# A change to a kernel

A Trainium2 kernel in raw Bass. Each change is traced through the code before it is run; then its result is given, and at the end why.

## The inputs

From the reference program:

~~~python
kernel_name = 'mk_xattn_ffn_d1_seqx_r4_282c24'
~~~

The reference program's inputs, by name, type and shape:

~~~text
x: float32 [32, 256, 256]
ctx_1024: float32 [32, 120, 256]
L0_xattn_Wq: float32 [256, 256]
L0_xattn_Wk: float32 [256, 256]
L0_xattn_Wv: float32 [256, 256]
L0_xattn_Wp: float32 [256, 256]
L0_xattn_bp: float32 [256]
L0_ffn_norm_weight: float32 [256]
L0_ffn_router_weight: float32 [16, 256]
L0_ffn_router_bias: float32 [16]
L0_ffn_fc1_weight: float32 [16, 1024, 256]
L0_ffn_fc1_bias: float32 [16, 1024]
L0_ffn_fc2_weight: float32 [16, 256, 1024]
L0_ffn_fc2_bias: float32 [16, 256]
~~~

## The kernel

This version passes the check below. Parts that the changes do not touch are left out, as marked.

~~~python
import concourse.bass as bass
from concourse import mybir
from contextlib import ExitStack
FP32 = mybir.dt.float32
FP32R = mybir.dt.float32r
BF16 = mybir.dt.bfloat16
FP16 = mybir.dt.float16
I32 = mybir.dt.int32
U32 = mybir.dt.uint32
ALU = mybir.AluOpType
ACT = mybir.ActivationFunctionType
AX = mybir.AxisListType
P = 128
B, S, D = 32, 256, 256
M = 120
H, DH = 16, 16
KD = D // P
TB = S // P
N = B * S
NT = N // P
E = 16
F = 1024
KF = F // P
CAP = N // E
NC = 8
CT = N // NC
TC = NT // NC
GT = CAP // P
# ... lines 29 to 39 left out
FE = 2
def attention_phase(nc, ctx, sem, bank, ident, L, search_consts, x, ctxT, wq, wk, wv, wp, bp, nw, rw, rb, out, xn_table):
    def sb(name, shape, dt):
        return ctx.enter_context(nc.sbuf_tensor(name, shape, dt))
# ... lines 44 to 94 left out
    pool_const, dve_const, search_const = sem("pool_const"), sem("dve_const"), sem("search_const")
# ... lines 96 to 117 left out
    def known(b):
        return isinstance(b, int)
    def batch(i, c, off):
        b, j = 2 * i + c - off, i + (c - off) // 2
        return b, (c - off) % 2, j, not known(b) or 0 <= b < B
    def run(eng, step, first, last):
        lo = last + 2 + (last + 2) % 2
        hi = (B + first) // 2 * 2
# ... lines 126 to 130 left out
        for s in range(hi, B + last):
# ... lines 132 to 134 left out
    def _(sp):
        def load_x(b, u):
            sp.dma_start(X[u][:, :, :], x[bass.ds(b, 1), :, :].rearrange("o (t p) d -> p (o t) d", p=P)) \
                .then_inc(x_loaded[u], 16)
        def load_ctx(b, u):
            sp.dma_start(CTX[u][:, :, :], ctxT[bass.ds(b, 1), :, :].rearrange("o (k p) m -> p (o k) m", p=P)) \
# ... lines 141 to 143 left out
        for t, w, loaded in ((wk_sb, wk, wk_loaded), (wq_sb, wq, w_loaded), (wv_sb, wv, w_loaded), (wp_sb, wp, w_loaded)):
            sp.dma_start(t[:, :, :], w.rearrange("(k p) c -> p k c", p=P)).then_inc(loaded, 16)
        sp.dma_start(bp_sb[:, :], bp.rearrange("(o d) -> o d", o=1).to_broadcast([P, D])).then_inc(w_loaded, 16)
        load_x(1, 1)
        load_ctx(1, 1)
        sp.dma_start(nw_sb[:, :], nw).then_inc(w_loaded, 16)
        sp.dma_start(rw_sb[:, :, :], rw.rearrange("(k p) e -> p k e", p=P)).then_inc(w_loaded, 16)
        sp.dma_start(rb_sb[:, :], rb.rearrange("(o d) -> o d", o=1).to_broadcast([P, E])).then_inc(w_loaded, 16)
        sp.wait_ge(pool_const, NCONST)
        sp.wait_ge(dve_const, 6)
        for u in range(2):
            sp.dma_start(KX[u][MAX_ROW:P:HP, :, :, :, :].bitcast(FP32).rearrange("p n f e m -> p (n f e m)"), ones[:, :]) \
                .then_inc(ones_moved, 16)
        def hold(s, value):
            wait(sp, s, value)
            if not known(value):
                sp.sem_inc(sp_passed, 1)
        def step(i, c):
            def attended():
                b, u, j, live = batch(i, c, 0)
                if live:
# ... lines 165 to 167 left out
                    sp.dma_start(OC[:, :, :].rearrange("p g q -> p (g q)"), PVS[0:P:2, :, :]).then_inc(oc_moved, 16)
            def row_sums():
                b, u, j, live = batch(i, c, 0)
                if live:
# ... lines 172 to 174 left out
                    sp.dma_start(RC[:, :, :].rearrange("p g q -> p (g q)"), PVS[1:P:2, :, :]).then_inc(rc_moved, 16)
            def maxima():
                b, u, j, live = batch(i, c, -1)
                if live:
                    hold(nmT_ready, b + 1)
                    sp.dma_start(QX[u][MAX_ROW:P:HP, :, :].bitcast(FP32), NMT[:, :].bitcast(FP32)).then_inc(max_moved[u], 16)
            def clear_maxima():
                b, u, j, live = batch(i, c, -2)
                if live:
                    hold(score_done, HN * (b - 1))
                    if known(b) and b < 2:
                        hold(dve_const, 6)
                    sp.dma_start(QX[u][MAX_ROW:P:HP, :, :].bitcast(FP32), no_max[:, :]).then_inc(qx_moved[u], 16)
            def queries(term, part, ready):
                b, u, j, live = batch(i, c, -2)
                if live:
                    hold(ready, b + 1)
                    hold(score_done, HN * (b - 1))
                    sp.dma_start(QX[u][term:P:4, :, :].bitcast(FP32).rearrange("p (n e) q -> p n (e q)", e=HE),
                                 part[:, :, :].bitcast(FP32).rearrange("p e q -> p (e q)")).then_inc(qx_moved[u], 16)
            def keys(term, part, ready):
                b, u, j, live = batch(i, c, -2)
                if live:
                    hold(ready, b + 1)
                    hold(score_done, HN * (b - 1))
                    sp.dma_start(KX[u][term:P:4, :, :, :, :].bitcast(FP32).rearrange("p n f e m -> p n (f e m)"),
                                 part[:, :, :, :].bitcast(FP32).rearrange("p f e m -> p (f e m)")).then_inc(kx_moved[u], 16)
            def rows():
                b, u, j, live = batch(i, c, -3)
                if live and not (known(b) and b < 2):
# ... lines 205 to 207 left out
            def context():
                b, u, j, live = batch(i, c, -3)
                if live and not (known(b) and b < 2):
# ... lines 211 to 213 left out
            def store_x1():
                b, u, j, live = batch(i, c, 2)
                if live:
                    hold(x1_ready, b + 1)
                    sp.dma_start(out[bass.ds(b, 1), :, :].rearrange("o (t p) d -> p (o t) d", p=P),
                                 X1[u][:, :, :]).then_inc(x1_stored[u], 16)
            def store_xn2():
                b, u, j, live = batch(i, c, 4)
                if live:
                    hold(xn2_ready, b + 1)
                    sp.dma_start(xn_table.rearrange("(p t) d -> p t d", t=NT)[:, bass.ds(TB * b, TB), :],
# ... lines 225 to 234 left out
            rows()
# ... lines 236 to 239 left out
        run(sp, step, -3, 4)
        for u in range(2):
            sp.wait_ge(x1_stored[u], 16 * (B // 2))
            sp.wait_ge(xn2_stored[u], 16 * (B // 2))
    @block.gpsimd
    def _(pool):
# ... lines 246 to 255 left out
        def step(i, c):
# ... lines 257 to 264 left out
            def normalise(src, mv, rstd, dst, ready):
                pool.sem_inc(pool_passed, 1)
                for t in range(TB):
                    ins = pool.tensor_scalar(dst[:, t, :], src[:, t, :], mv[:, t, 0:1], rstd[:, t:t + 1],
# ... lines 269 to 283 left out
            def rows2():
                b, u, j, live = batch(i, c, 2)
                if live:
                    wait(pool, xn2T_done, b - 1)
                    wait(pool, xn2_stored[u], 16 * j)
                    pool.wait_ge(rstd2_ready, b + 1)
                    normalise(X1[u], mv2[u], rstd2[u], XN2[u], xn2_ready)
            def residual():
                b, u, j, live = batch(i, c, -1)
                if live:
                    if known(b) and b == 0:
                        pool.wait_ge(w_loaded, 16 * 7)
                    wait(pool, x1_ready, b - 1)
                    pool.tensor_tensor(XB[u][:, :, :], X[u][:, :, :],
                                       bp_sb[:, :].rearrange("p (o d) -> p o d", o=1).to_broadcast([P, TB, D]),
                                       ALU.add).then_inc(xb_ready, 1)
            deviations(-2, mv1, ve1, rstd1, 1.0, EPS, stats1_ready, ve1_ready, rstd1_ready)
            rows1()
# ... lines 302 to 310 stand in the diff
        act.activation(warm[:, :], minus_half[:, 0:1], ACT.Exp)
        def step(i, c):
            def exp(k):
                b, u, j, live = batch(i, c, 0)
                if live:
                    act.wait_ge(score_done, HN * b + k // 2 + 1)
                    wait(act, pv_done, HN * (b - 2) + k // 2 + 1)
                    act.activation(PT[u][0:M, HE * k:HE * (k + 1), :], score_bank[k % 2][0:M, :], ACT.Exp, scale=SCALE) \
                        .then_inc(exp_ready, 1)
            def keep_pv(half, ready):
                b, u, j, live = batch(i, c, 0)
                if live:
                    act.wait_ge(pv_done, HN * b + 2 * (half + 1))
                    wait(act, oc_moved, 16 * b)
                    wait(act, rc_moved, 16 * b)
                    act.activation(PVS[:, half, :], pv_bank[half][:, :], ACT.Copy).then_inc(ready, 1)
            def rows():
                b, u, j, live = batch(i, c, -2)
# ... lines 329 to 354 left out
            def keys():
                b, u, j, live = batch(i, c, -2)
                if live:
# ... lines 358 to 361 left out
                    if known(b) and b == 0:
# ... lines 363 to 366 left out
            def rows2():
                b, u, j, live = batch(i, c, 3)
                if live:
                    act.wait_ge(xn2T_done, b + 1)
                    wait(act, logit_done, b - 1)
                    if known(b) and b == 0:
# ... lines 373 to 387 left out
            rows2()
            keep_pv(1, pvs1_ready)
            rows()
# ... lines 391 to 394 left out
    def _(dve):
# ... lines 396 to 400 left out
        def step(i, c):
# ... lines 402 to 425 left out
            def rows():
# ... lines 427 to 480 left out
            rows()
# ... lines 482 to 484 left out
    def _(pe):
        pe.wait_ge(pool_const, 2)
        pe.wait_ge(wk_loaded, 16)
        def step(i, c):
            def transpose_rows(dst, src, done):
                for k in range(KD):
                    for t in range(TB):
                        ins = pe.transpose(dst[:, k * S + t * P:k * S + (t + 1) * P], src[:, t, k * P:(k + 1) * P],
                                           ident[:, :])
                ins.then_inc(done, 1)
            def keys():
                b, u, j, live = batch(i, c, -3)
                if live:
                    pe.wait_ge(ctx_loaded[u], 16 * (j + 1))
                    if known(b) and b < 3:
# ... lines 500 to 507 left out
            def rows():
                b, u, j, live = batch(i, c, -2)
                if live:
                    pe.wait_ge(xn_ready, b + 1)
                    if known(b) and b < 2:
                        wait(pe, xnT_ready, b)
                    elif known(b) and b < 6:
# ... lines 515 to 518 left out
            def queries():
                b, u, j, live = batch(i, c, -2)
                if live:
                    if known(b) and b == 0:
                        pe.wait_ge(w_loaded, 16 * 7)
                    pe.wait_ge(xnT_ready, b + 1)
                    if known(b) and b < 5:
# ... lines 526 to 533 left out
            def values():
                b, u, j, live = batch(i, c, -2)
                if live:
                    pe.wait_ge(ctx_loaded[u], 16 * (j + 1))
                    if known(b) and b < 2:
                        wait(pe, va_ready, b)
                    elif known(b) and b == 2:
# ... lines 541 to 546 left out
            def max_scores(q):
                b, u, j, live = batch(i, c, -1)
                if live:
                    t, n = q // HN, q % HN
                    if q == 0:
                        if known(b) and b == 0:
# ... lines 553 to 560 left out
            def maxima():
                b, u, j, live = batch(i, c, -1)
                if live:
                    pe.wait_ge(max_ready, NQ * (b + 1))
                    if known(b) and b + 1 >= B:
# ... lines 566 to 583 left out
            def weigh(k, off):
                b, u, j, live = batch(i, c, off)
                if live:
                    if k == 0:
                        if known(b) and b + 1 >= B:
# ... lines 589 to 592 left out
                    if k == 2:
                        if known(b) and b + 2 >= B:
# ... lines 595 to 603 left out
            def project():
                b, u, j, live = batch(i, c, 1)
                if live:
                    pe.wait_ge(oT_ready, b + 1)
                    if known(b) and b + 1 >= B:
# ... lines 609 to 616 left out
            def rows2():
                b, u, j, live = batch(i, c, 3)
                if live:
                    pe.wait_ge(xn2_ready, b + 1)
                    if known(b) and b + 4 >= B:
                        pe.wait_ge(ql_ready, B)
# ... lines 623 to 626 left out
            def router_logits():
                b, u, j, live = batch(i, c, 3)
                if live:
                    pe.wait_ge(xn2T_ready, b + 1)
                    if known(b) and b + 4 >= B:
                        pe.wait_ge(nmT_ready, B)
# ... lines 633 to 640 left out
            rows2()
# ... lines 642 to 651 left out
            rows()
# ... lines 653 to 665 left out
def search_constants(pool, consts, same_e, same_e_below, same_e16, zero_row):
    pool.memset(same_e[:, :], 0.0).then_inc(consts, 1)
    pool.memset(zero_row[:, :], 0.0).then_inc(consts, 1)
    n = 2
    for k in range(-(NC - 1), NC):
        pool.wait_ge(consts, n)
        pool.affine_select(out=same_e[:, :], in_=same_e[:, :], compare_op=ALU.not_equal, fill=1.0, base=k * E,
                           pattern=[[-1, P]], channel_multiplier=1).then_inc(consts, 1)
        n += 1
    pool.wait_ge(consts, n)
    pool.affine_select(out=same_e_below[:, :], in_=same_e[:, :], compare_op=ALU.is_gt, fill=0.0, base=0,
                       pattern=[[1, P]], channel_multiplier=-1).then_inc(consts, 1)
    pool.tensor_copy(same_e16[:, :], same_e[:, :]).then_inc(consts, 1)
def sum_experts(eng, tree, src, ready):
    for k, dst in enumerate(tree):
# ... lines 681 to 683 left out
        eng.tensor_tensor(dst[:, :, :], src[:, :, 0:w], src[:, :, w:2 * w], ALU.add).then_inc(ready, 1)
        src = dst
def routed_phase(nc, ctx, sem, bank, ident, L, search_consts, slot_table, first_ranks, xn_table, w1T, b1, w2T, b2, nw, out):
    def sb(name, shape, dt):
        return ctx.enter_context(nc.sbuf_tensor(name, shape, dt))
    def pair(name, shape, dt):
        return [sb(f"{name}{u}", shape, dt) for u in range(2)]
    same_e, same_e_below, same_e16, zero_row = search_consts
    probs = sb("probs", [P, NT, E], FP32)
    W1, W2 = sb("W1", [P, KD, F], FP32), sb("W2", [P, KF, D], FP32)
# ... lines 694 to 696 left out
    XG = pair("XG", [P, GT, D], FP32)
# ... lines 698 to 700 left out
    ones16 = sb("ones16", [P, P], FP16)
    spread = sb("spread", [P, E, NC, TC], FP16)
# ... lines 703 to 705 left out
    row_f, row_of = sb("row_f", [P, E, GT], FP32), sb("row_of", [P, E + 2, GT], I32)
    rows2 = sb("rows2", [P, 2, GT, 2 * P], FP32)
    RI = pair("RI", [P, GT], I32)
    FR, first_place = pair("FR", [P, GT, P], FP32), pair("first_place", [P, GT], FP32)
    before = sb("before", [P, GT, P], FP16)
# ... lines 711 to 717 left out
    B2 = pair("B2", [P, D], FP32)
    II, IO = pair("II", [P, GT], I32), pair("IO", [P, GT], I32)
    GK = pair("GK", [P, GT], FP32)
    XTH, XTL = pair("XTH", [P, KD, CAP], FP32R), pair("XTL", [P, KD, CAP], FP32R)
    hf4 = sb("hf4", [P, 4, CAP], FP32)
    HH, HL = pair("HH", [P, KF, CAP], FP32R), pair("HL", [P, KF, CAP], FP32R)
    Y0 = sb("Y0", [P, GT, D], FP32)
    C = pair("C", [P, GT, D], FP32)
    ranked2 = sb("ranked2", [P, 2, CT], FP32)
    cand, missed, both = (sb(n, [P, 1], U32) for n in ("cand", "missed", "both"))
    bit = [sb(f"bit{u}", [P, 1], U32) for u in range(2)]
    missed_i, cand_i = (sb(n, [P, 1], I32) for n in ("missed_i", "cand_i"))
    count16 = sb("count16", [P, 1], FP16)
    counts = sb("counts", [P, 2], FP32)
    need = sb("need", [P, 8], FP32)
    warm_gelu = sb("warm_gelu", [P, 1], FP32)
    HF = [hf4[:, n, :] for n in range(4)]
    RK = [rows2[:, u, :, :] for u in range(2)]
    picked = [picked2[:, u, :, :] for u in range(2)]
    prefix, chosen = ranked2[:, 0, :], ranked2[:, 1, :]
    first_rows = [ranked2[:, u, :].rearrange("p (r w) -> p r w", w=2 * P) for u in range(2)]
    table_rows = rows2[:, :, :, :].rearrange("p u r w -> p (u r w)").rearrange("p (j s q) -> p j s q", s=2, q=P)
    W1_1 = HH[1][:, :, :].rearrange("p f (s k c) -> p s k f c", s=2, k=KD)
    mx, rsm = gate_total, no_gate
    LT = hf4[:, 0:2, :].rearrange("p n s -> p (n s)")
    junk = hf4[:, 2:4, :].rearrange("p n s -> p (n s)")
    LP = junk.rearrange("p (j q) -> p j q", j=TC)
    eq = Y0[:, :, :].rearrange("p g d -> p (g d)")
    gt = picked2[:, :, :, :].rearrange("p u r q -> p (u r q)")
    eq_count, gt_count = (C[u][:, :, :].rearrange("p g d -> p (g d)") for u in range(2))
    taken, gates = eq_count.rearrange("p (t e) -> p t e", e=E), gt_count.rearrange("p (j q) -> p j q", j=TC)
    expl = rows2[:, 0, :, :].rearrange("p r w -> p (r w)").rearrange("p (t e) -> p t e", e=E)
    tree_at = rows2[:, 1, :, :].rearrange("p r w -> p (r w)")
    tree, start = [], 0
    for k in range(4):
        w = NT * (E >> (k + 1))
        tree.append(tree_at[:, start:start + w].rearrange("p (t e) -> p t e", t=NT))
        start += w
    xt_bank = bank[0:2]
    h_bank = bank[2:6]
    y_bank = bank[6:8]
    last_bank = [bank[0], bank[1], bank[6], bank[7]]
    logits_t, cnt_bank, first_ends_bank = bank[0:2], bank[2], bank[3]
    ends_bank, taken_bank, gates_bank = bank[4:6], bank[6:8], bank[6:8]
    lp_ready, lt_done = sem("lp_ready"), sem("lt_done")
    step_dve, bit_ready = sem("step_dve"), sem("bit_ready")
    count_ready, total_done = sem("count_ready"), sem("total_done")
# ... lines 765 to 771 stand in the diff
    gathered = [sem(f"gathered{u}") for u in range(2)]
    first_ranked = [sem(f"first_ranked{u}") for u in range(2)]
    first_gated = [sem(f"first_gated{u}") for u in range(2)]
    ranked = [sem(f"ranked{u}") for u in range(2)]
    rank_consts, spread_ready, ends_done, ends_ready = (sem(n) for n in ("rank_consts", "spread_ready", "ends_done", "ends_ready"))
    below_ready, tile_ready, row_ready = sem("below_ready"), sem("tile_ready"), sem("row_ready")
    ri_ready, place_ready, idx_ready = sem("ri_ready"), sem("place_ready"), sem("idx_ready")
    gate_picked, gate_found = sem("gate_picked"), sem("gate_found")
    taken_done, gate_step, gates_ready = sem("taken_done"), sem("gate_step"), sem("gates_ready")
    gates_t_done, table_ready = sem("gates_t_done"), sem("table_ready")
    xt_done, xth_ready, xt_ready = sem("xt_done"), sem("xth_ready"), sem("xt_ready")
    h_done, hf_ready, hh_ready, hl_ready = sem("h_done"), sem("hf_ready"), sem("hh_ready"), sem("hl_ready")
    y_done, y0_ready, c_ready = sem("y_done"), sem("y0_ready"), sem("c_ready")
    added, gk_ready = sem("added"), sem("gk_ready")
    last_done, last_ready, last_c = sem("last_done"), sem("last_ready"), sem("last_c")
    pool_passed, dve_passed = sem("pool_passed_e"), sem("dve_passed_e")
    block = ctx.enter_context(nc.Block())
    @block.sync
    def _(sp):
        def load_1(e):
            sp.wait_ge(w1l_ready, 2 * e)
            sp.dma_start(W1[:, :, :], w1T[bass.ds(e, 1), :, :].rearrange("o (k p) f -> p (o k) f", p=P)) \
                .then_inc(w1_loaded, 16)
        def load_2(e):
            sp.wait_ge(w2l_ready, e)
            sp.dma_start(W2[:, :, :], w2T[bass.ds(e, 1), :, :].rearrange("o (k p) d -> p (o k) d", p=P)) \
                .then_inc(w2_loaded, 16)
        def load_b(e, u, first=False):
            if not first:
                sp.wait_ge(y0_ready, e)
            sp.dma_start(B2[u][:, :], b2[bass.ds(e, 1), :].to_broadcast([P, D])).then_inc(b2_loaded[u], 16)
        sp.dma_start(W1[:, :, :], w1T[0:1, :, :].rearrange("o (k p) f -> p (o k) f", p=P)).then_inc(w1_loaded, 16)
        sp.dma_start(W2[:, :, :], w2T[0:1, :, :].rearrange("o (k p) d -> p (o k) d", p=P)).then_inc(w2_loaded, 16)
        sp.dma_start(NW[:, :], nw).then_inc(c_loaded, 16)
        sp.dma_start(B1[:, :], b1).then_inc(c_loaded, 16)
        load_b(0, 0, True)
        load_b(1, 1, True)
        load_1(1)
        load_2(1)
        load_1(2)
        sp.wait_ge(prefix_ready, 1)
        for e in range(FE):
# ... lines 814 to 821 stand in the diff
        load_2(3)
        load_b(3, 1)
        with sp.Fori(2, E // 2) as i:
            for u in range(2):
                load_1(2 * i + u)
                load_2(2 * i + u)
# ... lines 828 to 835 stand in the diff
            e = 2 * i + u
            pool.wait_ge(ri_ready, e - 1)
            pool.sem_inc(pool_passed, 1)
            lookup(RK[u], slot_table, RI[u], ranked[u])
        def gather(i, u):
            e = 2 * i + u
            pool.wait_ge(idx_ready, e + 1)
            pool.wait_ge(xt_done, e - 1)
            pool.sem_inc(pool_passed, 1)
            lookup(XG[u], xn_table, II[u], gathered[u])
        def add_up(i, u, first):
            e = 2 * i + u
            pool.wait_ge(c_ready, e + 1)
            if not first:
                pool.wait_ge(added, 16 * GT * e)
            pool.sem_inc(pool_passed, 1)
            for g in range(GT):
                pool.indirect_dma_start(out=out, in_=C[u][:, g, :], in_offset=None, compute_op=ALU.add,
# ... lines 854 to 859 left out
        pool.iota(p_row[:, :], pattern=[[1, P]], base=0, channel_multiplier=0,
                  allow_small_or_imprecise_dtypes=True).then_inc(rank_consts, 1)
        pool.memset(row_of[:, E:E + 2, :], 0).then_inc(rank_consts, 1)
        pool.memset(ones16[:, :], 1.0).then_inc(rank_consts, 1)
        pool.wait_ge(mx_ready, 1)
        pool.tensor_tensor(expl, L[:, :, :], mx[:, :, :].to_broadcast([P, NT, E]), ALU.subtract).then_inc(lx_ready, 1)
        pool.wait_ge(ex_ready, 1)
        sum_experts(pool, tree, expl, sum_ready)
        pool.wait_ge(w1h_ready, 2)
        pool.tensor_tensor(W1L[:, :, :], W1[:, :, :], W1H[:, :, :].bitcast(FP32), ALU.subtract).then_inc(w1l_ready, 2)
        pool.wait_ge(w2h_ready, 1)
        pool.tensor_tensor(W2L[:, :, :], W2[:, :, :], W2H[:, :, :].bitcast(FP32), ALU.subtract).then_inc(w2l_ready, 1)
        pool.wait_ge(w1h_ready, 4)
        for k in range(KD):
            pool.tensor_tensor(W1_1[:, 1, k, :, :], W1[:, k, :].rearrange("p (f c) -> p f c", c=P),
                               W1_1[:, 0, k, :, :].bitcast(FP32), ALU.subtract).then_inc(w1l_ready, 1)
        pool.wait_ge(rsm_ready, 1)
# ... lines 877 to 893 stand in the diff
        add_up(0, 0, True)
        gather(2, 0)
        ranks(3, 0)
        add_up(0, 1, False)
        gather(2, 1)
        with pool.Fori(2, E // 2 - 2) as i:
            ranks(i + 1, 1)
            add_up(i - 1, 0, False)
            gather(i + 1, 0)
            ranks(i + 2, 0)
            add_up(i - 1, 1, False)
            gather(i + 1, 1)
        ranks(E // 2 - 1, 1)
        add_up(E // 2 - 3, 0, False)
        gather(E // 2 - 1, 0)
        add_up(E // 2 - 3, 1, False)
        gather(E // 2 - 1, 1)
# ... lines 911 to 914 left out
            pool.wait_ge(last_c, g + 1)
            if g == 0:
                pool.wait_ge(added, 16 * GT * (E - 1))
            pool.indirect_dma_start(out=out, in_=C[1][:, g, :], in_offset=None, compute_op=ALU.add,
                                    out_offset=bass.IndirectOffsetOnAxis(ap=IO[1][:, g:g + 1], axis=0)).then_inc(added, 16)
        pool.wait_ge(added, 16 * GT * E)
    @block.vector
    def _(dve):
        n = [0]
        def then(ins):
            n[0] += 1
            ins.then_inc(step_dve, 1)
            dve.wait_ge(step_dve, n[0])
        def decide(turn, r):
            m = 3 * ROUNDS * turn + (base + 3 * r)
            dve.tensor_scalar(junk, LT, cand[:, :].bitcast(FP32), None, ALU.is_ge, ALU.add,
                              accum_out=count16[:, :]).then_inc(count_ready, 1)
# ... lines 932 to 943 stand in the diff
        dve.tensor_reduce(mx[:, :, 0], L[:, :, :], axis=AX.X, op=ALU.max).then_inc(mx_ready, 1)
        dve.wait_ge(lt_done, 1)
        for j in range(2):
            ins = dve.tensor_copy(LT[:, 512 * j:512 * (j + 1)], logits_t[j][:, :])
        then(ins)
        dve.tensor_scalar(junk, LT, 0.0, None, ALU.is_ge, ALU.add, accum_out=count16[:, :]).then_inc(count_ready, 1)
        dve.memset(bit[0][:, :], 1 << 30).then_inc(bit_ready, 1)
        dve.wait_ge(total_done, 1)
        then(dve.tensor_scalar(missed_i[:, :], cnt_bank[:, 0:1], GMAX, None, ALU.is_lt))
        then(dve.tensor_scalar(cand_i[:, :], missed_i[:, :], 31, 31, ALU.logical_shift_left, ALU.arith_shift_right))
        dve.wait_ge(bit_ready, 1)
        then(dve.tensor_scalar(cand[:, :], cand_i[:, :].bitcast(U32), bit[0][:, :], None, ALU.bitwise_xor))
        base = n[0]
        for r in range(31 % ROUNDS):
            decide(0, r)
        with dve.Fori(0, 31 // ROUNDS) as turn:
            for r in range(31 % ROUNDS, 31 % ROUNDS + ROUNDS):
# ... lines 961 to 964 left out
        thr = cand[:, :].bitcast(FP32)
        dve.tensor_scalar(gt, LT, thr, None, ALU.is_gt, ALU.add, accum_out=counts[:, 0:1]).then_inc(step_dve, 1)
        dve.tensor_scalar(eq, LT, thr, None, ALU.is_equal, ALU.add, accum_out=counts[:, 1:2]).then_inc(step_dve, 1)
        n[0] += 2
        dve.wait_ge(step_dve, n[0])
# ... lines 970 to 978 left out
        def spread_of(lo, hi):
            dve.tensor_tensor(spread[:, lo:hi, :, :],
                              ident[:, :].rearrange("p (c e o) -> p e c o", e=E, o=1)[:, lo:hi, :, :].to_broadcast([P, hi - lo, NC, TC]),
                              prefix[:, P - 1:CT:P].rearrange("p (a b j) -> p a b j", a=1, b=1).to_broadcast([P, hi - lo, NC, TC]),
# ... lines 983 to 985 left out
        def tiles(g):
# ... lines 987 to 998 left out
            dve.tensor_copy(row_of[:, lo:hi, :], row_f[:, lo:hi, :]).then_inc(row_ready, 1)
        def gate_values():
            dve.wait_ge(taken_done, 1)
            dve.wait_ge(probs_ready, 1)
# ... lines 1003 to 1016 left out
            dve.tensor_tensor(gates.rearrange("p j (c e) -> p c j e", e=E), probs[:, :, :].rearrange("p (c j) e -> p c j e", j=TC),
                              gate_scale[:, :, :].rearrange("p (c j) o -> p c j o", j=TC).to_broadcast([P, NC, TC, E]),
                              ALU.mult).then_inc(gates_ready, 1)
        def next_rows(e, u):
            dve.tensor_copy(RI[u][:, :], row_of[:, bass.ds(e + 2, 1), :].rearrange("p o r -> p (o r)")).then_inc(ri_ready, 1)
        def numbers(e, u, at):
            tile = tile_of[:, bass.ds(e, 1), :].rearrange("p o r -> p (o r)")
            dve.scalar_tensor_tensor(II[u][:, :], at[u][:, :], float(NT), tile, ALU.mult, ALU.add)
            dve.scalar_tensor_tensor(out_row[:, bass.ds(e, 1), :].rearrange("p o r -> p (o r)"), tile, float(P), at[u][:, :],
                                     ALU.mult, ALU.add).then_inc(idx_ready, 1)
# ... lines 1027 to 1039 left out
        def find_first(u):
            dve.wait_ge(first_ranked[u], 16 * GT)
            count(u, FR, first_place, range(GT))
            dve.wait_ge(place_ready, u + 1)
            numbers(u, u, first_place)
# ... lines 1045 to 1047 left out
        def find(i, u, r):
# ... lines 1049 to 1052 left out
            if r == GT - 1:
                dve.wait_ge(gathered[u], 16 * GT * i)
# ... lines 1055 to 1064 left out
        def split_1(e, half):
# ... lines 1066 to 1068 left out
            dve.tensor_tensor(W1L[:, :, fs], W1[:, :, fs], W1H[:, :, fs].bitcast(FP32), ALU.subtract).then_inc(w1l_ready, 1)
# ... lines 1070 to 1073 left out
        def columns(i, u):
            e = 2 * i + u
            dve.wait_ge(xt_done, e + 1)
            for k in range(KD):
                ins = dve.tensor_scalar(XTH[u][:, k, :], xt_bank[k][:, :], NW[:, k:k + 1], None, ALU.mult)
            ins.then_inc(xth_ready, 1)
            dve.wait_ge(xth_ready, e + 1)
            for k in range(KD):
                ins = dve.scalar_tensor_tensor(XTL[u][:, k, :], xt_bank[k][:, :], NW[:, k:k + 1],
                                               XTH[u][:, k, :].bitcast(FP32), ALU.mult, ALU.subtract)
            ins.then_inc(xt_ready, 1)
# ... lines 1085 to 1094 left out
        def contributions(i, u, first=False):
# ... lines 1096 to 1102 left out
            dve.wait_ge(idx_ready, e + 1)
# ... lines 1104 to 1115 left out
        def turn(i, u):
            e = 2 * i + u
            split_1(e, 0)
            split_1(e, 1)
            columns(i, u)
            find_gates(i + u, 1 - u)
            contributions(i - 1, u, False)
            split_2(e - 1)
            hidden(i, u)
        dve.wait_ge(rank_consts, 5)
        dve.wait_ge(prefix_ready, 1)
        spread_of(0, 2)
        dve.wait_ge(ends_done, 1)
        ends_of(0, 2, first_ends_bank[:, 0:2 * NT])
        dve.wait_ge(ends_ready, 1)
        tiles(0)
        then(dve.scalar_tensor_tensor(eq, eq_count, need[:, 4:5], eq, ALU.is_le, ALU.mult))
        dve.tensor_tensor(chosen, gt, eq, ALU.add).then_inc(chosen_ready, 1)
        spread_of(2, E)
        find_first(0)
        gate_values()
# ... lines 1137 to 1143 stand in the diff
        next_rows(0, 0)
# ... lines 1145 to 1156 stand in the diff
            if f < GT:
                find(1, 0, f)
            low(0, 1, f)
        split_1(2, 0)
        split_1(2, 1)
        columns(1, 0)
        pick_first(0)
        pick_first(1)
        find_gates(1, 0)
        for r in range(GT):
            find(1, 1, r)
        find_gates(1, 1)
        contributions(0, 0, True)
        split_2(1)
        hidden(1, 0)
        tiles(3)
        split_1(3, 0)
        split_1(3, 1)
        columns(1, 1)
        find_gates(2, 0)
        contributions(0, 1, True)
        split_2(2)
        hidden(1, 1)
        tiles(4)
        with dve.Fori(2, E // 2 - 1) as i:
            turn(i, 0)
            turn(i, 1)
        turn(E // 2 - 1, 0)
        split_1(E - 1, 0)
        split_1(E - 1, 1)
        columns(E // 2 - 1, 1)
# ... lines 1188 to 1194 stand in the diff
        dve.wait_ge(added, 16 * GT * (E - 2))
        dve.wait_ge(c_ready, E - 1)
        dve.wait_ge(idx_ready, E)
        dve.tensor_copy(IO[1][:, :], out_row[:, E - 1, :])
        dve.wait_ge(gate_found, E)
        dve.tensor_copy(GK[1][:, :], all_gates[:, E - 1, :]).then_inc(gk_ready, 1)
        dve.wait_ge(gk_ready, E)
        dve.wait_ge(b2_loaded[1], 16 * (E // 2))
        for g in range(GT):
            dve.wait_ge(last_done, g + 1)
            dve.tensor_tensor(Y0[:, g, :], last_bank[g][:, 0:D], B2[1][:, :], ALU.add).then_inc(last_ready, 1)
            dve.wait_ge(last_ready, g + 1)
            dve.tensor_scalar(C[1][:, g, :], Y0[:, g, :], GK[1][:, g:g + 1], None, ALU.mult).then_inc(last_c, 1)
    @block.scalar
    def _(act):
        def split_1(e, half):
            fs = slice(F // 2 * half, F // 2 * (half + 1))
            act.wait_ge(w1_loaded, 16 * (e + 1))
            act.wait_ge(h_done, KF * e - KF // 2 * (1 - half))
            act.activation(W1H[:, :, fs], W1[:, :, fs], ACT.Copy).then_inc(w1h_ready, 1)
# ... lines 1215 to 1218 left out
        def gelu(i, u, f):
# ... lines 1220 to 1223 left out
            act.activation(HF[f % 4], h_bank[f % 4][:, :], ACT.Gelu, bias=B1[:, bass.ds(KF * e + f, 1)]).then_inc(hf_ready, 1)
# ... lines 1225 to 1228 left out
        def hidden(i, u, first=False):
            e = 2 * i + u
            for f in range(KF):
                gelu(i, u, f)
                if f == 0 and not first:
                    act.wait_ge(y_done, e - 1)
                if f:
                    high(i, u, f - 1)
            high(i, u, KF - 1)
        act.wait_ge(lx_ready, 1)
        act.activation(expl, expl, ACT.Exp).then_inc(ex_ready, 1)
        act.wait_ge(w1_loaded, 16)
        act.activation(W1H[:, :, :], W1[:, :, :], ACT.Copy).then_inc(w1h_ready, 2)
        act.wait_ge(w2_loaded, 16)
        act.activation(W2H[:, :, :], W2[:, :, :], ACT.Copy).then_inc(w2h_ready, 1)
        act.wait_ge(w1_loaded, 32)
        for k in range(KD):
            act.activation(W1_1[:, 0, k, :, :], W1[:, k, :].rearrange("p (f c) -> p f c", c=P), ACT.Copy).then_inc(w1h_ready, 1)
        act.wait_ge(c_loaded, 32)
        act.activation(warm_gelu[:, :], NW[:, 0:1], ACT.Gelu)
        act.wait_ge(prefix_ready, 1)
        act.wait_ge(probs_ready, 1)
        act.activation(table_rows[:, :, 0, :], prefix.rearrange("p (j q) -> p j q", q=P), ACT.Copy)
        act.wait_ge(gates_t_done, 1)
        for k in range(2):
            ins = act.activation(table_rows[:, TC // 2 * k:TC // 2 * (k + 1), 1, :],
                                 gates_bank[k][:, :].rearrange("p (j q) -> p j q", q=P), ACT.Copy)
        ins.then_inc(table_ready, 1)
        hidden(0, 0, True)
        hidden(0, 1, True)
        with act.Fori(1, E // 2 - 1) as i:
            for u in range(2):
                split_1(2 * i + u, 0)
                split_1(2 * i + u, 1)
                split_2(2 * i + (u - 1))
                hidden(i, u)
        split_1(E - 2, 0)
        split_1(E - 2, 1)
        split_2(E - 3)
        hidden(E // 2 - 1, 0)
        split_1(E - 1, 0)
# ... lines 1270 to 1282 stand in the diff
    def _(pe):
        pe.wait_ge(lp_ready, 1)
        for j in range(TC):
            ins = pe.transpose(logits_t[j // 4][:, P * (j % 4):P * (j % 4 + 1)], LP[:, j, :], ident[:, :])
        ins.then_inc(lt_done, 1)
        def total(turn, r):
            pe.wait_ge(count_ready, ROUNDS * turn + (r + 1))
            pe.matmul(cnt_bank[:, 0:1], same_e16[:, :], count16[:, :], start=True, stop=True).then_inc(total_done, 1)
        for r in range(32 % ROUNDS or ROUNDS):
            total(0, r)
        with pe.Fori(1, 32 // ROUNDS) as turn:
            for r in range(ROUNDS):
                total(turn, r)
        pe.wait_ge(count_ready, 33)
        pe.matmul(cnt_bank[:, 0:2], same_e[:, :], counts[:, :], start=True, stop=True)
        pe.matmul(cnt_bank[:, 2:4], same_e_below[:, :], counts[:, :], start=True, stop=True).then_inc(total_done, 1)
        def columns(i, u, first=False):
            e = 2 * i + u
            pe.wait_ge(gathered[u], 16 * GT * (i + 1))
            if not first:
                pe.wait_ge(xt_ready, e)
            for k in range(KD):
                for g in range(GT):
                    ins = pe.transpose(xt_bank[k][:, g * P:(g + 1) * P], XG[u][:, g, k * P:(k + 1) * P], ident[:, :])
            ins.then_inc(xt_done, 1)
# ... lines 1308 to 1311 left out
        def product(i, u, f, high, low, first=False):
# ... lines 1313 to 1315 left out
            for k in range(KD):
                ins = three(h_bank[f % 4][:, :], high[k], low[k], XTH[u][:, k, :], XTL[u][:, k, :], k == 0, k == KD - 1)
            ins.then_inc(h_done, 1)
        def up(i, u, fs, first=False):
            e = 2 * i + u
            for f in fs:
                w = slice(f * P, (f + 1) * P)
                if f == 0:
                    pe.wait_ge(xt_ready, e + 1)
                if f % (KF // 2) == 0:
                    pe.wait_ge(w1l_ready, 2 * e + 2 * f // KF + 1)
                product(i, u, f, [W1H[:, k, w] for k in range(KD)], [W1L[:, k, w] for k in range(KD)], first)
        def up_1():
            pe.wait_ge(xt_ready, 2)
            pe.wait_ge(w1l_ready, 4)
            for f in range(KF):
                product(0, 1, f, [HH[1][:, f, k * P:(k + 1) * P] for k in range(KD)],
                        [HH[1][:, f, (KD + k) * P:(KD + k + 1) * P] for k in range(KD)])
# ... lines 1334 to 1348 stand in the diff
                  start=True, stop=True).then_inc(ends_done, 1)
        pe.wait_ge(chosen_ready, 1)
        for j in range(TC):
            ins = pe.transpose(taken_bank[j // 4][:, P * (j % 4):P * (j % 4 + 1)], chosen[:, P * j:P * (j + 1)], ident[:, :])
        ins.then_inc(taken_done, 1)
        pe.wait_ge(spread_ready, 2)
        pe.matmul(ends_bank[0][:, 0:6 * NT], ones16[:, :], spread[:, 2:8, :, :].rearrange("p e c j -> p (e c j)"),
                  start=True, stop=True)
        pe.matmul(ends_bank[1][:, :], ones16[:, :], spread[:, 8:16, :, :].rearrange("p e c j -> p (e c j)"),
                  start=True, stop=True).then_inc(ends_done, 1)
        pe.wait_ge(gates_ready, 1)
# ... lines 1360 to 1383 stand in the diff
            for g in range(GT // 2):
                ins = down_block(last_bank[g][:, 0:D], 1, g, f)
                if f == KF - 1:
                    ins.then_inc(last_done, 1)
        pe.wait_ge(y0_ready, E)
        for g in range(GT // 2, GT):
            for f in range(KF):
                ins = down_block(last_bank[g][:, 0:D], 1, g, f)
            ins.then_inc(last_done, 1)
def program(nc, x, ctxT, wq, wk, wv, wp, bp, nw, rw, rb, w1T, b1, w2T, b2, out):
    xn_table = nc.dram_tensor("xn_table", [N, D], FP32, kind="Internal").ap()
    slot_table = nc.dram_tensor("slot_table", [E * NT, 2 * P], FP32, kind="Internal").ap()
    first_ranks = nc.dram_tensor("first_ranks", [FE * NT, P], FP32, kind="Internal").ap()
    with ExitStack() as ctx:
        def sem(name):
            return ctx.enter_context(nc.semaphore(name))
        bank = [ctx.enter_context(nc.psum_tensor(f"bank{n}", [P, 512], FP32)) for n in range(8)]
        ident = ctx.enter_context(nc.sbuf_tensor("ident", [P, P], FP32))
        L = ctx.enter_context(nc.sbuf_tensor("L", [P, NT, E], FP32))
        search_consts = [ctx.enter_context(nc.sbuf_tensor(name, shape, dt)) for name, shape, dt in
                         (("same_e", [P, P], FP32), ("same_e_below", [P, P], FP32), ("same_e16", [P, P], FP16),
                          ("zero_row", [P, CT], FP32))]
        with ExitStack() as phase:
            attention_phase(nc, phase, sem, bank, ident, L, search_consts, x, ctxT, wq, wk, wv, wp, bp, nw, rw, rb, out, xn_table)
        with ExitStack() as phase:
            routed_phase(nc, phase, sem, bank, ident, L, search_consts, slot_table, first_ranks, xn_table, w1T, b1, w2T, b2,
                         nw, out.rearrange("b s d -> (b s) d"))
def kernel(**inputs):
# ... lines 1412 to 1434 left out
    out = nc.dram_tensor("out_dram", (B, S, D), FP32, kind="ExternalOutput").ap()
# ... lines 1436 to 1438 left out
~~~

## The check

Each version is built for the chip and then run in the instruction-level simulator with its race detector on. The run must end, and the outputs must be finite and agree with the reference within bounds. A version can fail by a data race, a semaphore race, a deadlock, NaN or inf, wrong values, a read of memory that it has not written, or a refusal by the build. The simulator fills memory that was never written with NaN and refuses most reads of bytes that still belong to an earlier tile. The race detector takes semaphore waits and drains, with what follows from them, as order. Queue order serves between TensorE's matmuls and transposes, except in the row-tile case below; on another engine it does not order a compute instruction's write after an earlier compute instruction's read, whatever the distance. It also counts as data races, when nothing orders them, two engines on one PSUM bank and 32-partition quadrant, reads included; two matmuls from different row tiles of one tiling mode into one bank and quadrant; and two Pool instructions in which different Q7 cores both read or both write the same 16 partitions, the cores being counted from each operand's start partition. A wait on an engine's compute instruction covers its earlier compute instructions. Most reads of SBUF or PSUM bytes last written under another tensor's name are refused, padding included.

## Change 1, to the kernel above

~~~diff
--- before.py
+++ after.py
@@ -302,9 +302,10 @@
             attended()
             residual()
             rows2()
+            if known(i) and 2 * i + c == B - 1:
+                search_constants(pool, search_const, *search_consts)
             deviations(1, mv2, ve2, rstd2, 1.0 + EPS, EPS * EPS, stats2_ready, ve2_ready, rstd2_ready)
         run(pool, step, -2, 2)
-        search_constants(pool, search_const, *search_consts)
     @block.scalar
     def _(act):
         act.wait_ge(pool_const, NCONST)
@@ -765,7 +766,7 @@
     mx_ready, lx_ready, ex_ready = sem("mx_ready"), sem("lx_ready"), sem("ex_ready")
     sum_ready, rsm_ready, probs_ready = sem("sum_ready"), sem("rsm_ready"), sem("probs_ready")
     need_ready, prefix_ready, chosen_ready = sem("need_ready"), sem("prefix_ready"), sem("chosen_ready")
-    first_stored, slot_stored = sem("first_stored"), sem("slot_stored")
+    first_stored, early_stored, slot_stored = sem("first_stored"), sem("early_stored"), sem("slot_stored")
     w1_loaded, w2_loaded, c_loaded = sem("w1_loaded"), sem("w2_loaded"), sem("c_loaded")
     w1h_ready, w1l_ready, w2h_ready, w2l_ready = (sem(n) for n in ("w1h_ready", "w1l_ready", "w2h_ready", "w2l_ready"))
     b2_loaded = [sem(f"b2_loaded{u}") for u in range(2)]
@@ -814,8 +815,12 @@
             sp.dma_start(first_ranks.rearrange("(e c j) p -> e c (j p)", e=FE, c=NC)[e], prefix[e:P:E, :]) \
                 .then_inc(first_stored, 16)
         sp.wait_ge(table_ready, 1)
-        sp.dma_start(slot_table.rearrange("(e c j) w -> c e (j w)", e=E, c=NC),
-                     table_rows.rearrange("p j s q -> p (j s q)")).then_inc(slot_stored, 16)
+        rows = table_rows.rearrange("p j s q -> p (j s q)")
+        for e in (2, 0, 1, 3):
+            sp.dma_start(slot_table.rearrange("(e c j) w -> e c (j w)", e=E, c=NC)[e], rows[e:P:E, :]).then_inc(early_stored, 16)
+        for c in range(NC):
+            sp.dma_start(slot_table.rearrange("(e c j) w -> c e (j w)", e=E, c=NC)[c, 4:E, :], rows[E * c + 4:E * (c + 1), :]) \
+                .then_inc(slot_stored, 16)
         load_2(2)
         load_b(2, 0)
         load_1(3)
@@ -828,8 +833,8 @@
                 load_b(2 * i + u, u)
     @block.gpsimd
     def _(pool):
-        def lookup(dst, table, rows, done):
-            for g in range(GT):
+        def lookup(dst, table, rows, done, gs=range(GT)):
+            for g in gs:
                 pool.indirect_dma_start(out=dst[:, g, :], out_offset=None, in_=table,
                                         in_offset=bass.IndirectOffsetOnAxis(ap=rows[:, g:g + 1], axis=0)).then_inc(done, 16)
         def ranks(i, u):
@@ -877,17 +882,20 @@
         pool.tensor_tensor(probs[:, :, :], expl, rsm[:, :, :].to_broadcast([P, NT, E]), ALU.mult).then_inc(probs_ready, 1)
         pool.wait_ge(first_stored, 16 * FE)
         pool.wait_ge(row_ready, 1)
-        for u in range(2):
-            lookup(FR[u], first_ranks, row_of[:, u, :], first_ranked[u])
-        for u in range(2):
-            pool.wait_ge(idx_ready, u + 1)
-            lookup(XG[u], xn_table, II[u], gathered[u])
-        pool.wait_ge(slot_stored, 16)
+        lookup(FR[0], first_ranks, row_of[:, 0, :], first_ranked[0])
+        lookup(FR[1], first_ranks, row_of[:, 1, :], first_ranked[1], range(GT // 2))
+        pool.wait_ge(idx_ready, 1)
+        lookup(XG[0], xn_table, II[0], gathered[0])
+        lookup(FR[1], first_ranks, row_of[:, 1, :], first_ranked[1], range(GT // 2, GT))
+        pool.wait_ge(idx_ready, 2)
+        lookup(XG[1], xn_table, II[1], gathered[1])
+        pool.wait_ge(early_stored, 64)
         ranks(1, 0)
         for u in range(2):
             lookup(first_rows[u], slot_table, row_of[:, u, :], first_gated[u])
         gather(1, 0)
         ranks(1, 1)
+        pool.wait_ge(slot_stored, 16 * NC)
         ranks(2, 0)
         gather(1, 1)
         ranks(2, 1)
@@ -932,12 +940,12 @@
             dve.tensor_scalar(bit[(r + 1) % 2][:, :], bit[r % 2][:, :], 1, None, ALU.logical_shift_right) \
                 .then_inc(bit_ready, 1)
             dve.wait_ge(bit_ready, ROUNDS * turn + (r + 2))
-            dve.tensor_tensor(both[:, :], cand[:, :], bit[(r + 1) % 2][:, :], ALU.bitwise_xor).then_inc(step_dve, 1)
+            dve.tensor_scalar(both[:, :], cand[:, :], bit[(r + 1) % 2][:, :], None, ALU.bitwise_xor).then_inc(step_dve, 1)
             dve.wait_ge(total_done, ROUNDS * turn + (r + 2))
             dve.tensor_scalar(missed[:, :], cnt_bank[:, 0:1], GMAX, bit[r % 2][:, :], ALU.is_lt, ALU.mult) \
                 .then_inc(step_dve, 1)
             dve.wait_ge(step_dve, m + 2)
-            dve.tensor_tensor(cand[:, :], both[:, :], missed[:, :], ALU.bitwise_xor).then_inc(step_dve, 1)
+            dve.tensor_scalar(cand[:, :], both[:, :], missed[:, :], None, ALU.bitwise_xor).then_inc(step_dve, 1)
             dve.wait_ge(step_dve, m + 3)
         dve.tensor_copy(LP.rearrange("p j (c e) -> p j c e", e=E),
                         L[:, :, :].rearrange("p (c j) e -> p j c e", j=TC)).then_inc(lp_ready, 1)
@@ -1137,7 +1145,6 @@
         dve.wait_ge(ends_done, 2)
         ends_of(2, 8, ends_bank[0][:, 0:6 * NT])
         ends_of(8, 16, ends_bank[1][:, :])
-        find_first(1)
         dve.wait_ge(ends_ready, 3)
         tiles(1)
         dve.wait_ge(row_ready, 2)
@@ -1145,12 +1152,13 @@
         next_rows(1, 1)
         dve.wait_ge(c_loaded, 32)
         columns(0, 0)
+        find_first(1)
         dve.wait_ge(table_ready, 1)
         dve.sem_inc(y0_ready, 1)
         for f in range(KF):
             if f == 2:
                 tiles(2)
-            if f == KF // 2:
+            if f == 5:
                 columns(0, 1)
             low(0, 0, f)
         for f in range(KF):
@@ -1188,7 +1196,7 @@
         contributions(E // 2 - 2, 1)
         split_2(E - 2)
         for f in range(KF):
-            if f == KF // 2:
+            if f == 2:
                 contributions(E // 2 - 1, 0)
                 split_2(E - 1)
             low(E // 2 - 1, 1, f)
@@ -1270,13 +1278,13 @@
         split_1(E - 1, 1)
         split_2(E - 2)
         for f in range(KF):
-            if f == KF // 2:
+            if f == 2:
                 high(E // 2 - 1, 1, f - 1)
                 split_2(E - 1)
             gelu(E // 2 - 1, 1, f)
             if f == 0:
                 act.wait_ge(y_done, E - 2)
-            if f and f != KF // 2:
+            if f and f != 2:
                 high(E // 2 - 1, 1, f - 1)
         high(E // 2 - 1, 1, KF - 1)
     @block.tensor
@@ -1334,15 +1342,20 @@
         def down_block(o, u, g, f):
             w = slice(g * P, (g + 1) * P)
             return three(o, HH[u][:, f, w], HL[u][:, f, w], W2H[:, f, :], W2L[:, f, :], f == 0, f == KF - 1)
-        def down(i, u):
+        def down(i, u, between=None):
             e = 2 * i + u
             pe.wait_ge(y0_ready, e + 1)
             pe.wait_ge(w2l_ready, e + 1)
             pe.wait_ge(hl_ready, KF * (e + 1))
             for g in range(GT):
+                if g == GT // 2 and between:
+                    columns(*between)
                 for f in range(KF):
                     ins = down_block(y_bank[g // 2][:, (g % 2) * D:(g % 2 + 1) * D], u, g, f)
             ins.then_inc(y_done, 1)
+        def keep_clock(times):
+            for _ in range(times):
+                pe.matmul(h_bank[3][:, :], ones16[:, :], spread[:, 8:16, :, :].rearrange("p e c j -> p (e c j)"), start=True, stop=True)
         pe.wait_ge(rank_consts, 5)
         pe.wait_ge(spread_ready, 1)
         pe.matmul(first_ends_bank[:, 0:2 * NT], ones16[:, :], spread[:, 0:2, :, :].rearrange("p e c j -> p (e c j)"),
@@ -1360,24 +1373,23 @@
         for j in range(TC):
             ins = pe.transpose(gates_bank[j // 4][:, P * (j % 4):P * (j % 4 + 1)], gates[:, j, :], ident[:, :])
         ins.then_inc(gates_t_done, 1)
+        keep_clock(3)
         columns(0, 0, True)
-        up(0, 0, range(KF // 2), True)
+        keep_clock(5)
+        up(0, 0, range(5), True)
         columns(0, 1)
-        up(0, 0, range(KF // 2, KF), True)
+        up(0, 0, range(5, KF), True)
         up_1()
         with pe.Fori(0, E // 2 - 2) as i:
             for u in range(2):
-                columns(i + 1, u)
-                down(i, u)
+                down(i, u, (i + 1, u))
                 up(i + 1, u, range(KF))
-        columns(E // 2 - 1, 0)
-        down(E // 2 - 2, 0)
+        down(E // 2 - 2, 0, (E // 2 - 1, 0))
         up(E // 2 - 1, 0, range(KF))
-        columns(E // 2 - 1, 1)
-        down(E // 2 - 2, 1)
-        up(E // 2 - 1, 1, range(KF // 2))
+        down(E // 2 - 2, 1, (E // 2 - 1, 1))
+        up(E // 2 - 1, 1, range(2))
         down(E // 2 - 1, 0)
-        up(E // 2 - 1, 1, range(KF // 2, KF))
+        up(E // 2 - 1, 1, range(2, KF))
         pe.wait_ge(w2l_ready, E)
         for f in range(KF):
             pe.wait_ge(hl_ready, KF * (E - 1) + (f + 1))
~~~

### Trace

**Step 1. Hunks in order.**
- Pool, attention: `search_constants` moves from after `run` into `step`, under `known(i) and 2 * i + c == B - 1`. Touches `same_e`, `same_e_below`, `same_e16`, `zero_row`, semaphore `search_const`.
- New semaphore `early_stored`.
- SP: one store of `table_rows` into `slot_table` becomes 4 stores on `early_stored` and 8 on `slot_stored`.
- Pool: `lookup` gains `gs`.
- Pool: first lookups are reordered; `ranks(1, 0)` now follows `wait_ge(early_stored, 64)`; `wait_ge(slot_stored, 16 * NC)` comes after `ranks(1, 1)`.
- DVE `decide`: two `tensor_tensor` XORs become `tensor_scalar` with a pointer scalar.
- DVE: `find_first(1)` moves after `columns(0, 0)`; `columns(0, 1)` moves to f == 5.
- DVE and ACT tails: the split moves from f == 4 to f == 2.
- PE: `down` may call `columns` halfway; `keep_clock` adds matmuls into `h_bank[3]`; the `up` ranges become 5 and 2.

**Step 2. search_constants placement.** Is it emitted exactly once? `run` has lo = 4 and hi = (32 - 2)//2*2 = 30, and its final visible loop is `range(30, 34)`. Value 31 gives i = 15, c = 1, a known integer. The prologue loop is left out, but 31 lies outside its range below 4. Inside, each `affine_select` still waits on `consts` at n = 2, 3, and so on, so the in-place chain is ordered. The total of increments is the same as before, which suits any consumer's final count.

**Step 3. Shapes of the new stores.** `rows[e:P:E, :]` takes 8 partitions with 2048 fp32 each (8 * 2 * 128). The destination view `[e]` is [8, 8*256]. `rows[E * c + 4:E * (c + 1), :]` takes 12 partitions against `[c, 4:E, :]`, [12, 2048]. Partition p = 16c + e, the same layout as `prefix[e:P:E, :]`. The counts are 4 * 16 = 64 and 8 * 16 = 128 = 16 * NC. These agree.

**Step 4. Do early gathers read rows not yet stored?** `ranks(1, 0)` is e = 2 with RI[0] from `row_of` entry 2 (`next_rows(0, 0)` reads e + 2). The `first_rows` lookups use entries 0 and 1. `ranks(1, 1)` uses entry 3. Experts 0 to 3 are what `early_stored` covers. `ranks(2, 0)`, expert 4, follows the `slot_stored` wait. If the race detector treated an indirect access as the entire table, the unordered accumulates of `add_up` over g into `out` would conflict too, so concrete rows are the likelier basis. The DRAM side looks sound.

**Step 5. Does anything overwrite the source of the late stores?** The source is `table_rows = rows2[:, :, :, :]...`, the whole of `rows2`. The lookup's destination is `RK = [rows2[:, u, :, :] for u in range(2)]`, the same tensor. The unchanged `ranks` runs `pool.wait_ge(ri_ready, e - 1)`, then `lookup(RK[u], slot_table, RI[u], ranked[u])`.

Before the change, `pool.wait_ge(slot_stored, 16)` stood ahead of `ranks(1, 0)` and covered the whole reading of `rows2`. Now only `wait_ge(early_stored, 64)` precedes it. At that point SP may have issued the 8 stores, but nothing on Pool has waited for one of them.

Trip by trip: SP passes `table_ready`, issues four stores of 8 partitions, then for c = 0 a read of partitions 4 to 15, all 2048 elements, and so on to c = 7, partitions 116 to 127. Pool, once the four have landed, issues four indirect DMAs writing `rows2[:, 0, g, :]` on all 128 partitions. Partitions 4 to 15, elements 0 to 1023, are written by the gather and read by the c = 0 store.

Could another path order them? `ri_ready` is incremented by `next_rows`, a DVE copy of `row_of` after `row_ready` 2, which does not depend on `slot_stored`. The early stores are issued earlier on SP, so their completion says nothing of the later ones; the Trainium skill's DMA page says completion is not FIFO per issuing engine and that only the completion semaphore gives order. `ranks(1, 1)` repeats the conflict on `rows2[:, 1]`. The first wait on `slot_stored` comes only afterwards. This is a write after an unordered read: a data race, which could also put wrong rows into `slot_table`.

**Step 6. keep_clock's bank.** `h_bank = bank[2:6]`, so `h_bank[3]` is bank[5]; `ends_bank = bank[4:6]`, so `ends_bank[1]` is bank[5] too. `keep_clock(3)` follows the `gates_t_done` transposes, which wait only on `gates_ready`. DVE increments `gates_ready` inside `gate_values()`, and only after it waits `ends_done` 2 and runs `ends_of(8, 16, ends_bank[1][:, :])`. So PE may write bank[5] while DVE has yet to read it, or is reading it. No PE wait on `ends_ready` is printed between them. The values recomputed are identical, but the check counts TensorE and VectorE on one bank and quadrant as a race, and the Trainium skill's PSUM page names this a collision. The body of `ends_of` is left out, but its argument is that bank. `keep_clock(5)` waits in addition on `gathered[0]`, whose chain is `find_first(0)`, earlier than `ends_of` on DVE; that gives no order either.

**Step 7. XOR operands.** `tensor_scalar(both, cand, bit, None, bitwise_xor)` has U32 operands with a [P, 1] pointer scalar. The Trainium skill's scalar-operand page says raw-bit mode passes a 4-byte pointer scalar as raw bits, so the XOR is exact. `step_dve` counts remain three per round.

**Step 8. Waits of the reordered start.** DVE `columns(0, 0)` needs `xt_done` 1, from PE after `gathered[0]` reaches 64, from Pool after `idx_ready` 1, from `find_first(0)`. None needs `find_first(1)`. Pool then issues the second half of FR[1], `first_ranked[1]` reaches 64, `find_first(1)` raises `idx_ready` to 2, and XG[1] follows. `table_ready` hangs on ACT after `gates_t_done`, which PE reaches before `columns(0, 0, True)`. No cycle.

**Step 9. Moved splits.** PE does f = 0 to 4 of expert 0, then `columns(0, 1)`; DVE does `low` for 0 to 4, then `columns(0, 1)`. Both agree on 5. In the tail PE does f = 0 and 1, then `down(E // 2 - 1, 0)`; ACT finishes `high` of f = 1 and does `split_2(E - 1)`; DVE runs `contributions(E // 2 - 1, 0)` after low 0 and 1. These match at 2. `columns` halfway through `down` writes banks 0 and 1, while `down` writes 6 and 7; it waits on `gathered` and `xt_ready` e, neither of which needs that `down` to end. No hang shows.

**Step 10. Weighing.** Two unordered pairs stand: bank[5] between `keep_clock(3)` and `ends_of(8, 16, ...)`, met first, and `rows2` between the late `slot_stored` stores and `ranks(1, 0)`. Both belong to the same class, and the second rests wholly on printed lines. Wrong values would at most follow. The forecast is a data race.

Verdict before the run: it fails with a data race (chance of passing: 4 in 100).

### Result

The version failed with a data race.

~~~text
PsumBankConflict: PSUM bank conflict (core 0): PE WRITE(bank5) and the earlier DVE READ(bank5) both use PSUM bank 5, partitions 0-31, and nothing orders them: the earlier instruction is DVE instruction #948 and engine PE is only synchronized with DVE instructions through #946.
Prior Instruction I-4600 : DVE TensorCopy out=[dt.float16@ends_set+512:[[1024, 128], [1, 512]]] in=[dt.float32@bank5_set:[[512, 128], [1, 512]]]  update:S[ends_ready]++1
Current Instruction I-5835 :  PE Matmult out=[dt.float32@bank5_set:[[512, 128], [1, 512]]] in=[dt.float16@spread_set+512:[[1024, 128], [1, 512]], dt.float16@ones16_set:[[128, 128], [1, 128]]] start_tensor_calc=True stop_tensor_calc=True tile_size=(128, 128) tile_position=(0, 0) 
~~~

## Trying a fix

Step 6 found this fault: I-5835 is the PE matmul of `keep_clock(3)` into bank5, and I-4600, DVE #948, is the `ends_of` copy out of bank5 that raises `ends_ready`, while PE knows DVE only through #946. A PE wait for `ends_ready` 3 supplies the order. Step 5's `rows2` race is mended too: `ranks(1, 0)` goes behind `slot_stored`.

~~~diff
--- before.py
+++ after.py
@@ -891,10 +891,10 @@
         lookup(XG[1], xn_table, II[1], gathered[1])
         pool.wait_ge(early_stored, 64)
-        ranks(1, 0)
         for u in range(2):
             lookup(first_rows[u], slot_table, row_of[:, u, :], first_gated[u])
+        pool.wait_ge(slot_stored, 16 * NC)
+        ranks(1, 0)
         gather(1, 0)
         ranks(1, 1)
-        pool.wait_ge(slot_stored, 16 * NC)
         ranks(2, 0)
         gather(1, 1)
@@ -1374,4 +1374,5 @@
             ins = pe.transpose(gates_bank[j // 4][:, P * (j % 4):P * (j % 4 + 1)], gates[:, j, :], ident[:, :])
         ins.then_inc(gates_t_done, 1)
+        pe.wait_ge(ends_ready, 3)
         keep_clock(3)
         columns(0, 0, True)
~~~

DVE reaches `ends_ready` 3 with nothing more from PE than `ends_done` 2, already issued, so the new wait cannot close a cycle. The gathers into `rows2` now follow all 12 stores, while the `first_rows` lookups still start after four; they write `ranked2`, whose readers come before `table_ready`. The main risk is the detector treating those lookups as touching rows of `slot_table` that the late stores write, or a fault in left-out lines. Chance of passing: 80 in 100.

The patched version passed the check.

The patched version passed in the simulator; it was not run on a chip. With both waits in, bank5 and `rows2` raise no report, but the `rows2` race was never reported and neither hunk ran alone. By the code both waits cure. Given up are the early starts of `ranks(1, 0)`, `gather(1, 0)` and `ranks(1, 1)`; the `first_rows` lookups keep theirs. `keep_clock` could instead write `h_bank[1]`, whose last printed reader, `ends_of(0, 2, ...)`, precedes `gate_values()`.

## Why change 1 failed

The deciding rule, one bank and quadrant shared by PE and DVE without order, is in the check and the Trainium skill's PSUM page. In the passing kernel the next PE write of bank[5] was `product` at f == 3, behind `xt_ready` from `columns(0, 0)`, which follows `ends_of`. If the accesses overlap, that page says, a chip raises `PSUM_COLLISION` and the reader mostly gets wrong data; identical values do not help.

The trace in hindsight. Step 6 decided it, with the reported bank and engines. Its clause "only after it waits `ends_done` 2" is false if read as putting the increment last: `gate_values()` comes before that wait, as the step's conclusion needs. The step leaned on the left-out body of `ends_of`; the message confirms its read of bank5.

Step 5's `rows2` race was not reported, since the bank conflict stopped the first run and the patched version has the missing wait. By the printed lines it holds. Step 4's reading of indirect accesses fits the pass: the `first_rows` lookups are still not ordered with the late stores into `slot_table`.

To carry over. When matmuls are added to a PE queue, list every view of the target bank and find the PE wait that covers the last read or write of it on each other engine; a semaphore raised earlier on that engine's queue does not.
